# A change to a kernel

A Trainium2 kernel in Tile for eight cores. Each change is traced through the code before it is run; then its result is given, and at the end why.

## The inputs

From the reference program:

~~~python
kernel_name = 'mk_xattn_ffn_d1_seqx_r8_f8f17d'
~~~

The reference program's inputs, by name, type and shape, before any split over the cores:

~~~text
x: bfloat16 [2, 256, 256]
ctx_512: bfloat16 [2, 512, 64]
L0_xattn_Wq: bfloat16 [2048, 256]
L0_xattn_w_kc_q: bfloat16 [16, 128, 192]
L0_xattn_w_kc_kv: bfloat16 [16, 128, 64]
L0_xattn_W_qr: bfloat16 [16, 192, 64]
L0_xattn_W_kr: bfloat16 [16, 64, 64]
L0_xattn_Wo: bfloat16 [256, 2048]
L0_ffn_gate_weight: bfloat16 [32, 256]
L0_ffn_e_score_correction_bias: bfloat16 [32]
L0_ffn_w1: bfloat16 [32, 128, 256]
L0_ffn_w3: bfloat16 [32, 128, 256]
L0_ffn_w2: bfloat16 [32, 256, 128]
L0_ffn_ws1: bfloat16 [128, 256]
L0_ffn_ws3: bfloat16 [128, 256]
L0_ffn_ws2: bfloat16 [256, 128]
~~~

## The kernel

This version passes the check below.

~~~python
import numpy as np
import ml_dtypes
import concourse.bass as bass
from concourse import mybir
from concourse.kernels.custom_comms.mesh import (
    tile_mesh_allgather_device,
    tile_mesh_alltoall_device,
    tile_mesh_reducescatter_device,
)
BF = mybir.dt.bfloat16
F32 = mybir.dt.float32
ACT = mybir.ActivationFunctionType
ALU = mybir.AluOpType
AX = mybir.AxisListType
GROUPS = [list(range(8))]
ALL = ("core_a", "core_b", "hbm")
def input_shard_spec():
    return {
        "L0_xattn_Wq": (ALL, None),
        "L0_xattn_w_kc_q": (ALL, None, None),
        "L0_xattn_w_kc_kv": (ALL, None, None),
        "L0_xattn_W_qr": (ALL, None, None),
        "L0_xattn_W_kr": (ALL, None, None),
        "L0_xattn_Wo": (None, ALL),
        "L0_ffn_w1": (ALL, None, None),
        "L0_ffn_w3": (ALL, None, None),
        "L0_ffn_w2": (ALL, None, None),
    }
def _rope(length, dim):
    inv = (1.0 / (np.float32(10000.0) ** (np.arange(0, dim, 2, dtype=np.float32) / np.float32(dim)))).astype(np.float32)
    f = np.arange(length, dtype=np.float32)[:, None] * inv[None, :]
    return np.repeat(np.sin(f), 2, axis=-1), np.repeat(np.cos(f), 2, axis=-1)
def _q_tables():
    sin, cos = _rope(256, 192)
    s = (np.arange(4)[:, None] + 4 * np.arange(64)[None, :]).reshape(-1)
    c, z = cos[s].T, sin[s].T
    sp = np.concatenate([z[96:], -z[:96]], 0)
    t = np.stack(
        [c[:128], sp[:128], np.concatenate([c[128:], c[128:]], 0), np.concatenate([sp[128:], sp[128:]], 0)], 1
    )
    return t.astype(ml_dtypes.bfloat16)
def _k_tables():
    sin, cos = _rope(512, 64)
    sg = sin.copy()
    sg[:, :32] *= -1
    t = np.stack([cos.reshape(128, 4, 64), sg.reshape(128, 4, 64)], 1)
    return t.astype(ml_dtypes.bfloat16)
def kernel(tc, ins, outs):
    nc = tc.nc
    out = outs[0]
    V, S, G, P, T = nc.vector, nc.scalar, nc.gpsimd, nc.sync, nc.tensor
    x = ins["x"]
    xf = x.rearrange("b s d -> (b s) d")
    qt_d = nc.inline_tensor(_q_tables(), name="c_qt")
    oh = np.zeros((4, 4, 128), np.float32)
    for e in range(4):
        oh[e, e] = 1
    oh_d = nc.inline_tensor(oh.astype(ml_dtypes.bfloat16), name="c_oh")
    sel = np.zeros((128, 4, 64), np.float32)
    for q in range(128):
        for n in range(4):
            sel[q, n, 4 * (q % 16) + n] = 1
    ca_d = nc.inline_tensor(
        np.concatenate([np.eye(128, dtype=np.float32), sel.reshape(128, 256)], 1).astype(ml_dtypes.bfloat16), name="c_a"
    )
    kt_d = nc.inline_tensor(_k_tables(), name="c_kt")
    mf_d = nc.inline_tensor(
        np.concatenate(
            [np.eye(64, dtype=np.float32), np.broadcast_to(-np.arange(32, dtype=np.float32) * np.float32(1e-30), (64, 32))], 1
        ),
        name="c_mf",
    )
    E = mybir.EngineType
    with tc.sbuf_pool(name="sb", bufs=1) as sb, tc.psum_pool(name="ps", bufs=8) as ps, tc.manual_schedule(
        engines={E.PE, E.DVE, E.Activation, E.SP}
    ):
        cnt = [0]
        def bank(dt=F32):
            cnt[0] += 1
            return ps.tile([128, 512 if dt == F32 else 1024], dt, name=f"bank{cnt[0]}", tag="bank")
        def t_(shape, dt, name):
            return sb.tile(shape, dt, name=name)
        xt = t_([128, 4, 256], BF, "xt")
        ca = t_([128, 384], BF, "ca")
        idb = ca[:, 0:128]
        selb = ca[:, 128:384].rearrange("p (n t) -> p n t", n=4)
        kt = t_([128, 2, 4, 64], BF, "kt")
        wq = t_([128, 2, 256], BF, "wq")
        kcq = t_([128, 2, 192], BF, "kcq")
        ctx = t_([128, 2, 4, 64], BF, "ctx")
        wkr = t_([128, 2, 64], BF, "wkr")
        qt = t_([128, 4, 256], BF, "qt")
        wqa = t_([128, 2, 64], BF, "wqa")
        wqa2 = t_([128, 2, 64], BF, "wqa2")
        wqb = t_([128, 2, 64], BF, "wqb")
        kckv = t_([128, 2, 64], BF, "kckv")
        wo = t_([128, 2, 256], BF, "wo")
        w1 = t_([128, 4, 256], BF, "w1")
        w3 = t_([128, 4, 256], BF, "w3")
        w2 = t_([128, 4, 2, 128], BF, "w2")
        ws1 = t_([128, 256], BF, "ws1")
        ws3 = t_([128, 256], BF, "ws3")
        ws2 = t_([128, 2, 128], BF, "ws2")
        gw = t_([32, 256], BF, "gw")
        bias = t_([64, 32], BF, "bias")
        mf = t_([64, 96], F32, "mf")
        idf = mf[:, 0:64]
        tie = mf[:, 64:96]
        xres = t_([64, 256], BF, "xres")
        eps = t_([128, 1], F32, "eps")
        S.preload_act_table_set("natural_log_exp_and_others")
        Wqr = ins["L0_xattn_W_qr"].rearrange("h i r -> i h r")
        xv = xf.rearrange("(p n) d -> p n d", n=4)
        wkr_d = ins["L0_xattn_W_kr"].rearrange("h d r -> d h r")
        wu = t_([128, 512], BF, "wu")
        V.memset(wu[:], 0.0)
        V.memset(eps[:], 1e-5)
        one1 = t_([128, 1], BF, "one1")
        V.memset(one1[:], 1.0)
        on4 = t_([4, 4, 128], BF, "on4")
        P.dma_start(out=xt[:, 0:2, :], in_=xv[:, 0:2, :])
        P.dma_start(out=xt[:, 2:4, :], in_=xv[:, 2:4, :])
        P.dma_start(out=ca[:, 0:128], in_=ca_d[:, 0:128])
        P.dma_start(out=wq[:], in_=ins["L0_xattn_Wq"].rearrange("(h k) d -> k h d", h=2))
        P.dma_start(out=kcq[:], in_=ins["L0_xattn_w_kc_q"].rearrange("h k q -> k h q"))
        G.dma_start(out=wkr[0:64], in_=wkr_d)
        P.dma_start(out=ctx[:], in_=ins["ctx_512"].rearrange("b (p c) d -> p b c d", c=4))
        P.dma_start(out=kt[:], in_=kt_d[:, :, :, :])
        G.dma_start(out=wkr[64:128], in_=wkr_d)
        P.dma_start(out=wo[:], in_=ins["L0_xattn_Wo"].rearrange("(c p) f -> p c f", p=128))
        P.dma_start(out=qt[:], in_=qt_d[:, :, :])
        P.dma_start(out=kckv[:], in_=ins["L0_xattn_w_kc_kv"].rearrange("h k d -> k h d"))
        G.dma_start(out=wqa[:], in_=Wqr[0:128])
        G.dma_start(out=wqa2[0:96], in_=Wqr[96:192])
        G.dma_start(out=wqa2[96:128], in_=Wqr[0:32])
        for v, o in ((0, 128), (1, 32)):
            for h in range(2):
                P.dma_start(out=wqb[64 * h : 64 * h + 64, v, :], in_=Wqr[o : o + 64, h])
        P.dma_start(out=w1[:], in_=ins["L0_ffn_w1"].rearrange("e i d -> i e d"))
        P.dma_start(out=w3[:], in_=ins["L0_ffn_w3"].rearrange("e i d -> i e d"))
        P.dma_start(out=w2[:], in_=ins["L0_ffn_w2"].rearrange("e (p c) i -> p e c i", c=2))
        P.dma_start(out=on4[:], in_=oh_d[:, :, :])
        P.dma_start(out=gw[:], in_=ins["L0_ffn_gate_weight"][:, :])
        P.dma_start(out=bias[:], in_=ins["L0_ffn_e_score_correction_bias"][:].partition_broadcast(64))
        P.dma_start(out=mf[:], in_=mf_d[:, :])
        P.dma_start(out=ws1[:], in_=ins["L0_ffn_ws1"][:, :])
        P.dma_start(out=ws3[:], in_=ins["L0_ffn_ws3"][:, :])
        P.dma_start(out=ws2[:], in_=ins["L0_ffn_ws2"].rearrange("(p c) i -> p c i", c=2))
        P.dma_start(out=ca[:, 128:384], in_=ca_d[:, 128:384])
        pid = P.partition_id()
        P.dma_start(out=xres[:], in_=xf[bass.ds(pid * 64, 64), :])
        op8 = t_([128, 8, 8], BF, "op8")
        tile_mesh_allgather_device(tc, op8[:], wu[:, 0:8], "R P F -> S P R F", replica_groups=GROUPS)
        st = t_([128, 4, 6], F32, "st")
        mv = t_([128, 4, 2], F32, "mv")
        rstd = t_([128, 4], F32, "rstd")
        xh = t_([128, 4, 256], BF, "xh")
        xT = t_([128, 2, 4, 128], BF, "xT")
        qT = t_([128, 4, 128], BF, "qT")
        A = t_([128, 2, 3, 128], BF, "A")
        kv = t_([128, 2, 4, 64], BF, "kv")
        kr1 = t_([128, 2, 4, 64], BF, "kr1")
        kvT = t_([128, 2, 2, 128], BF, "kvT")
        krT = t_([128, 2, 2, 256], BF, "krT")
        def ln_stats(m):
            for n in (2 * m, 2 * m + 1):
                V.bn_stats(st[:, n, :], xt[:, n, :])
            for n in (2 * m, 2 * m + 1):
                V.bn_aggr(mv[:, n, :], st[:, n, :])
        def ln_rstd(m):
            sl = slice(2 * m, 2 * m + 2)
            S.activation(rstd[:, sl], mv[:, sl, 1], ACT.Ln, bias=eps[:])
            S.activation(rstd[:, sl], rstd[:, sl], ACT.Exp, scale=-0.5)
        def ln_apply(m):
            for n in (2 * m, 2 * m + 1):
                V.tensor_scalar(xh[:, n, :], xt[:, n, :], mv[:, n, 0:1], rstd[:, n : n + 1], ALU.subtract, ALU.mult)
        def x_transpose(m):
            b = bank(BF)
            bv = b[:, :512].rearrange("p (c n q) -> p c n q", c=2, n=2)
            for n in range(2):
                for c in range(2):
                    T.transpose(bv[:, c, n, :], xh[:, 2 * m + n, 128 * c : 128 * c + 128], idb)
            return bv
        def x_t_out(m, bv):
            V.tensor_copy(xT[:, :, 2 * m : 2 * m + 2, :], bv)
        def fold():
            for c in range(2):
                b = bank()
                bv = b[:, :384].rearrange("p (h q) -> p h q", h=2)
                for h in range(2):
                    T.matmul(bv[:, h, :], wq[:, h, 128 * c : 128 * c + 128], kcq[:, h, :], start=True, stop=True)
                S.copy(A[:, c, 0:2, :], bv[:, :, 0:128])
                S.copy(A[:, c, 2, :].rearrange("p (h q) -> p h q", h=2), bv[:, :, 128:192])
        bc = [128, 2, 4, 64]
        half = [128, 2, 4, 32]
        def kv_rot():
            for o, i in ((0, 32), (32, 0)):
                G.tensor_tensor(
                    kr1[:, :, :, o : o + 32],
                    ctx[:, :, :, i : i + 32],
                    kt[:, 1, :, o : o + 32].unsqueeze(1).to_broadcast(half),
                    ALU.mult,
                )
        def kv_mul():
            V.tensor_tensor(kv[:], ctx[:], kt[:, 0].unsqueeze(1).to_broadcast(bc), ALU.mult)
        def kv_add():
            V.tensor_tensor(kv[:], kv[:], kr1[:], ALU.add)
        def kv_transpose():
            b = bank(BF)
            bv = b[:, :512].rearrange("p (b c q) -> p b c q", b=2, c=2)
            for b_ in range(2):
                for ci in range(2):
                    T.transpose(bv[:, b_, ci, :], kv[:, b_, 2 * ci : 2 * ci + 2, :].rearrange("p c d -> p (c d)"), idb)
            V.tensor_copy(kvT[:], bv)
        def k_proj():
            kb = [bank(), bank()]
            for b_ in range(2):
                for cp in range(2):
                    T.matmul(
                        kb[cp][:, 256 * b_ : 256 * b_ + 256],
                        wkr[64 * cp : 64 * cp + 64].rearrange("p h r -> p (h r)"),
                        kvT[64 * cp : 64 * cp + 64, b_].rearrange("p c q -> p (c q)"),
                        start=True,
                        stop=True,
                    )
            return [k_[:].rearrange("p (b q) -> p b q", b=2) for k_ in kb]
        def q_big(m):
            xa = t_([128, 2, 2, 128], BF, f"xa{m}")
            xb = t_([128, 2, 128], BF, f"xb{m}")
            pa = bank()
            pav = pa[:].rearrange("p (n h q) -> p n h q", n=2, h=2)
            pb = bank()
            pbv = pb[:, :256].rearrange("p (n q) -> p n q", n=2)
            for h in range(2):
                for c in range(2):
                    T.matmul(
                        pav[:, :, h, :], A[:, c, h, :], xT[:, c, 2 * m : 2 * m + 2, :], start=(c == 0), stop=(c == 1)
                    )
            for c in range(2):
                T.matmul(pbv, A[:, c, 2, :], xT[:, c, 2 * m : 2 * m + 2, :], start=(c == 0), stop=(c == 1))
            return xa, xb, pav, pbv
        def q_big_out(xs):
            S.copy(xs[0][:], xs[2])
            S.copy(xs[1][:], xs[3])
        def rope_q(m, xs, k, dst):
            src, r = (xs[0], 4) if k < 2 else (xs[1], 2)
            o = t_([128, 2, r, 64], BF, f"rq{m}{k}")
            i = (
                src[:].rearrange("p n h (b q) -> p n (h b) q", b=2)
                if r == 4
                else src[:].rearrange("p n (b q) -> p n b q", b=2)
            )
            tab = qt[:, k, 128 * m : 128 * m + 128].rearrange("p (n q) -> p n q", n=2)
            eng = G if (m == 1 and k >= 2) else V
            eng.tensor_tensor(o[:], i, tab.unsqueeze(2).to_broadcast([128, 2, r, 64]), ALU.mult)
            dst.append(o)
        def q_proj(m, pr):
            pq = bank()
            pqv = pq[:, :256].rearrange("p (n q) -> p n q", n=2)
            for k, w in ((0, wqa), (1, wqa2)):
                av = pr[k][:].rearrange("p n (h b) q -> p n h (b q)", h=2)
                for h in range(2):
                    T.matmul(pqv[64 * h : 64 * h + 64], w[:, h, :], av[:, :, h, :], start=(k == 0), stop=False)
            for k in (2, 3):
                tv = pr[k][:].rearrange("p n b q -> p n (b q)")
                for h in range(2):
                    hs = slice(64 * h, 64 * h + 64)
                    T.matmul(pqv[hs], wqb[hs, k - 2, :], tv[hs], start=False, stop=(k == 3))
            return pqv
        def q_out(m, pqv):
            S.copy(qT[:, 2 * m : 2 * m + 2, :], pqv)
        PT = t_([128, 2, 4, 4, 128], BF, "PT")
        pr_ = t_([128, 8, 512], BF, "pr_")
        nm = t_([128, 8], F32, "nm")
        ssm = t_([128, 8], F32, "ssm")
        ri = t_([128, 8], F32, "ri")
        dg = t_([128, 2, 128], BF, "dg")
        ctxT = t_([128, 4, 128], BF, "ctxT")
        sps, stp, opb = {}, {}, {}
        def score(n):
            for h in range(2):
                sps[n, h] = bank()
            for b_ in range(2):
                for h in range(2):
                    T.matmul(
                        sps[n, h][64 * b_ : 64 * b_ + 64, :],
                        qT[64 * h : 64 * h + 64, n, 64 * b_ : 64 * b_ + 64],
                        krT[64 * h : 64 * h + 64, b_].rearrange("p c q -> p (c q)"),
                        start=True,
                        stop=True,
                    )
        def rmax(n, h):
            i = 2 * n + h
            V.reduce_max(nm[:, i : i + 1], sps[n, h][:], AX.X, negate=True)
        def pexp(n, h, sums=False):
            i = 2 * n + h
            kw = dict(accum_out=ssm[:, i : i + 1]) if sums else {}
            S.activation(pr_[:, i, :], sps[n, h][:], ACT.Exp, bias=nm[:, i : i + 1], **kw)
        def diag(n, h):
            i = 2 * n + h
            V.reciprocal(ri[:, i : i + 1], ssm[:, i : i + 1])
            V.tensor_scalar(dg[:, h, :], idb, ri[:, i : i + 1], None, ALU.mult)
        def p_t(n, h):
            b = stp[n, h] = bank(BF)
            for k in range(4):
                T.transpose(b[:, 128 * k : 128 * k + 128], pr_[:, 2 * n + h, 128 * k : 128 * k + 128], idb)
        def p_out(n, h, copy):
            copy(PT[:, h, :, n, :], stp[n, h][:, 0:512].rearrange("p (k q) -> p k q", k=4))
        def p_ts(n, h, nb):
            stp[n, h] = [bank() for _ in range(nb)]
            for k in range(4):
                r = 4 // nb
                T.matmul(
                    stp[n, h][k // r][:, 128 * (k % r) : 128 * (k % r) + 128],
                    pr_[:, 2 * n + h, 128 * k : 128 * k + 128],
                    dg[:, h, :],
                    start=True,
                    stop=True,
                )
        def p_outs(n, h, i, copy):
            r = 4 // len(stp[n, h])
            copy(PT[:, h, r * i : r * i + r, n, :], stp[n, h][i][:, 0 : 128 * r].rearrange("p (k q) -> p k q", k=r))
        def attn_v(n, sums=True):
            opb[n] = op = bank()
            for b_ in range(2):
                for k in range(4):
                    for h in range(2):
                        T.matmul(
                            op[64 * h : 64 * h + 64, 64 * b_ : 64 * b_ + 64],
                            kv[:, b_, 2 * (k % 2) + k // 2, :],
                            PT[:, h, k, n, 64 * b_ : 64 * b_ + 64],
                            start=(k == 0),
                            stop=(k == 3),
                        )
            if sums:
                for h in range(2):
                    for k in range(4):
                        T.matmul(op[:, 128 + h : 129 + h], PT[:, h, k, n, :], one1[:], start=(k == 0), stop=(k == 3))
        def ctx_out(n, copy):
            copy(ctxT[:, n, :], opb[n][:, 0:128])
        woT = t_([128, 2, 256], BF, "woT")
        N = t_([128, 256], BF, "N")
        def fold_o_t():
            b = bank(BF)
            bv = b[:, :512].rearrange("p (h c q) -> p h c q", h=2, c=2)
            for h in range(2):
                for c in range(2):
                    T.transpose(bv[:, h, c, :], wo[:, c, 128 * h : 128 * h + 128], idb)
            S.copy(woT[:], bv.rearrange("p h c q -> p h (c q)"))
        def fold_o():
            nb = bank()
            for h in range(2):
                T.matmul(nb[64 * h : 64 * h + 64, :256], kckv[:, h, :], woT[:, h, :], start=True, stop=True)
            S.copy(N[:], nb[:, :256])
        po = t_([128, 4, 256], BF, "po")
        pt0 = t_([128, 4, 256], F32, "pt0")
        def out_proj(n):
            b = [bank(), bank()]
            for h in range(2):
                T.matmul(
                    b[h][:, 0:256], ctxT[64 * h : 64 * h + 64, n, :], N[64 * h : 64 * h + 64, :], start=True, stop=True
                )
            return b
        def out_norm_a(n, b):
            i = 2 * n
            S.activation(pt0[:, n, :], b[0][:, 0:256], ACT.Copy, scale=ri[:, i : i + 1])
        def out_norm_b(n, b):
            i = 2 * n
            V.scalar_tensor_tensor(
                po[:, n, :], b[1][:, 0:256], ri[:, i + 1 : i + 2], pt0[:, n, :], ALU.mult, ALU.add
            )
        def recip(n):
            V.reciprocal(ri[:, 2 * n : 2 * n + 2], opb[n][:, 128:130])
        def out_proj_s(n):
            b = bank()
            T.matmul(b[:, 0:256], ctxT[:, n, :], N[:], start=True, stop=True)
            return b
        def exchange(m, dst, src):
            sl = slice(2 * m, 2 * m + 2)
            tile_mesh_alltoall_device(tc, dst[:, sl, :], src[:, sl, :], "R (S p) n d -> S (R p) n d", replica_groups=GROUPS)
        Vc, Sc = V.tensor_copy, S.copy
        def warm(k, n=512):
            b = bank()
            for _ in range(k):
                T.matmul(b[:, 0:n], wu[:, 0:128], wu[:, 0:n], start=True, stop=True)
        w1T = t_([128, 4, 2, 128], BF, "w1T")
        w3T = t_([128, 4, 2, 128], BF, "w3T")
        w2T = t_([128, 4, 256], BF, "w2T")
        wsT = t_([128, 2, 2, 128], BF, "wsT")
        ws2T = t_([128, 256], BF, "ws2T")
        gT = t_([128, 2, 32], F32, "gT")
        def w_in_t(src):
            b = bank(BF)
            bv = b[:].rearrange("p (e c q) -> p e c q", e=4, c=2)
            for e in range(4):
                for c in range(2):
                    T.transpose(bv[:, e, c, :], src[:, e, 128 * c : 128 * c + 128], idb)
            return bv
        def w2_t():
            b = bank(BF)
            bv = b[:].rearrange("p (e c q) -> p e c q", e=4, c=2)
            for e in range(4):
                for c in range(2):
                    T.transpose(bv[:, e, c, :], w2[:, e, c, :], idb)
            return bv
        def ws_t():
            b = bank(BF)
            bv = b[:, :768].rearrange("p (s c q) -> p s c q", s=3, c=2)
            for c in range(2):
                T.transpose(bv[:, 0, c, :], ws1[:, 128 * c : 128 * c + 128], idb)
                T.transpose(bv[:, 1, c, :], ws3[:, 128 * c : 128 * c + 128], idb)
                T.transpose(bv[:, 2, c, :], ws2[:, c, :], idb)
            return bv
        gsum = t_([32, 1], F32, "gsum")
        gc = t_([32, 256], F32, "gc")
        warm(8)
        ln_stats(0)
        ln_rstd(0)
        ln_stats(1)
        ln_rstd(1)
        fold()
        ln_apply(0)
        b0 = x_transpose(0)
        ln_apply(1)
        b1 = x_transpose(1)
        fold_o_t()
        kv_rot()
        kv_mul()
        x_t_out(0, b0)
        x_t_out(1, b1)
        kv_add()
        xs0 = q_big(0)
        q_big_out(xs0)
        kv_transpose()
        fold_o()
        xs1 = q_big(1)
        kb = k_proj()
        S.copy(xs1[0][:], xs1[2])
        pr0, pr1 = [], []
        for k in range(4):
            rope_q(0, xs0, k, pr0)
        Sc(krT[:, :, 1, :], kb[1])
        S.copy(xs1[1][:], xs1[3])
        pq = q_proj(0, pr0)
        Vc(krT[:, :, 0, :], kb[0])
        q_out(0, pq)
        for k in range(4):
            rope_q(1, xs1, k, pr1)
        score(0)
        score(1)
        rmax(0, 0)
        rmax(0, 1)
        pexp(0, 0)
        pq = q_proj(1, pr1)
        q_out(1, pq)
        pexp(0, 1)
        rmax(1, 0)
        p_t(0, 0)
        score(2)
        rmax(1, 1)
        pexp(1, 0)
        p_t(0, 1)
        pexp(1, 1)
        p_out(0, 0, Vc)
        score(3)
        rmax(2, 0)
        p_t(1, 0)
        p_out(0, 1, Vc)
        pexp(2, 0)
        rmax(2, 1)
        p_t(1, 1)
        p_out(1, 0, Vc)
        p_out(1, 1, Sc)
        rmax(3, 0)
        pexp(2, 1)
        p_t(2, 0)
        attn_v(0)
        rmax(3, 1)
        ctx_out(0, Sc)
        p_t(2, 1)
        pexp(3, 0, True)
        p_out(2, 0, Vc)
        attn_v(1)
        pexp(3, 1, True)
        diag(3, 0)
        p_out(2, 1, Vc)
        p_ts(3, 0, 1)
        ctx_out(1, Vc)
        recip(0)
        recip(1)
        ob0 = out_proj(0)
        attn_v(2)
        diag(3, 1)
        p_outs(3, 0, 0, Sc)
        out_norm_a(0, ob0)
        p_ts(3, 1, 2)
        out_norm_b(0, ob0)
        ob1 = out_proj(1)
        p_outs(3, 1, 0, Sc)
        p_outs(3, 1, 1, Vc)
        out_norm_a(1, ob1)
        ctx_out(2, Vc)
        attn_v(3, False)
        out_norm_b(1, ob1)
        ra = t_([128, 4, 256], BF, "ra")
        exchange(0, ra, po)
        ob2 = out_proj(2)
        recip(2)
        ctx_out(3, Vc)
        out_norm_a(2, ob2)
        ob3 = out_proj_s(3)
        out_norm_b(2, ob2)
        Sc(po[:, 3, :], ob3[:, 0:256])
        exchange(1, ra, po)
        w1p = w_in_t(w1)
        w3p = w_in_t(w3)
        V.reduce_sum(gsum[:], gw[:], AX.X)
        V.tensor_scalar(gsum[:], gsum[:], 1.0 / 256.0, None, ALU.mult)
        V.tensor_scalar(gc[:], gw[:], gsum[:], None, ALU.subtract)
        Vc(w1T[:], w1p)
        Sc(w3T[:], w3p)
        gtb = bank()
        for c in range(2):
            T.transpose(gtb[:, 32 * c : 32 * c + 32], gc[:, 128 * c : 128 * c + 128], idf[:32, :32])
        Vc(gT[:], gtb[:, :64].rearrange("p (c e) -> p c e", c=2))
        x2 = t_([64, 256], F32, "x2")
        xn = t_([64, 256], BF, "xn")
        st2 = t_([64, 6], F32, "st2")
        mv2 = t_([64, 2], F32, "mv2")
        rs2 = t_([64, 1], F32, "rs2")
        nrs = t_([64, 1], F32, "nrs")
        px_ = bank()
        px = px_[:64, :256]
        T.matmul(px, idb[:64, :64], xres[:], start=True, stop=False)
        warm(5)
        for n in range(4):
            T.matmul(px, selb[:, n, :], ra[:, n, :], start=False, stop=(n == 3))
        w2p = w2_t()
        warm(2)
        V.bn_stats(st2[:], px)
        V.bn_aggr(mv2[:], st2[:])
        S.activation(rs2[:], mv2[:, 1:2], ACT.Ln, bias=eps[:64])
        S.activation(rs2[:], rs2[:], ACT.Exp, scale=-0.5)
        V.tensor_scalar(xn[:], px, mv2[:, 0:1], rs2[:], ALU.subtract, ALU.mult)
        S.copy(x2[:], px)
        warm(2)
        V.tensor_scalar(nrs[:], rs2[:], -1.0, None, ALU.mult)
        xb_ = bank(BF)
        xbv = xb_[:, :128].rearrange("p (c t) -> p c t", c=2)
        for c in range(2):
            T.transpose(xbv[:, c, :], xn[:, 128 * c : 128 * c + 128], idb[:64, :64])
        xnT = t_([128, 2, 64], BF, "xnT")
        Vc(xnT[:].rearrange("p c (j q) -> p c j q", j=4), xbv.rearrange("p c (q j) -> p c j q", j=4))
        xall = t_([128, 8, 2, 64], BF, "xall")
        tile_mesh_allgather_device(tc, xall[:], xnT[:], "R P c t -> S P R c t", replica_groups=GROUPS)
        gb = bank()
        gbv = gb[:, :128].rearrange("p (c t) -> p c t", c=2)
        for c in range(2):
            T.transpose(gbv[:, c, :], x2[:, 128 * c : 128 * c + 128], idf)
        xF = t_([128, 2, 64], F32, "xF")
        Vc(xF[:], gbv)
        lg = bank()
        for c in range(2):
            T.matmul(lg[:64, :32], xF[:, c, :], gT[:, c, :], start=(c == 0), stop=(c == 1))
        sc = t_([64, 33], F32, "sc")
        sfc = t_([64, 32], F32, "sfc")
        m8 = t_([64, 4, 8], F32, "m8")
        gs = t_([64, 8], F32, "gs")
        g8 = t_([64, 8], F32, "g8")
        mk = t_([64, 33], F32, "mk")
        t8 = t_([64, 8], F32, "t8")
        sw = t_([64, 33], F32, "sw")
        ssum = t_([64, 1], F32, "ssum")
        cw = t_([64, 32], BF, "cw")
        G.memset(gs[:], -1e30)
        G.memset(sc[:, 32:33], 1e-20)
        G.memset(mk[:, 32:33], 1e30)
        S.activation(sc[:, 0:32], lg[:64, :32], ACT.Exp, scale=nrs[:])
        S.activation(sc[:, 0:32], sc[:, 0:32], ACT.Ln, bias=1.0)
        S.activation(sc[:, 0:32], sc[:, 0:32], ACT.Exp, scale=-1.0)
        S.preload_act_table(ACT.Silu)
        V.tensor_tensor(sfc[:], sc[:, 0:32], bias[:], ALU.add)
        for g in range(4):
            V.max(m8[:, g, :], sfc[:, 8 * g : 8 * g + 8])
        V.tensor_tensor(gs[:, 0:4], m8[:, :, 0], m8[:, :, 1], ALU.add)
        V.max(g8[:], gs[:])
        V.scalar_tensor_tensor(
            mk[:, 0:32].rearrange("p (g e) -> p g e", g=4),
            gs[:, 0:4].unsqueeze(2).to_broadcast([64, 4, 8]),
            g8[:, 1:2],
            sfc[:].rearrange("p (g e) -> p g e", g=4),
            ALU.is_ge,
            ALU.mult,
        )
        V.tensor_tensor(mk[:, 0:32], mk[:, 0:32], tie, ALU.add)
        V.max(t8[:], mk[:, 0:32])
        V.scalar_tensor_tensor(sw[:], mk[:], t8[:, 3:4], sc[:], ALU.is_ge, ALU.mult, accum_out=ssum[:])
        V.reciprocal(ssum[:], ssum[:])
        V.tensor_scalar(cw[:], sw[:, 0:32], ssum[:], 2.5, ALU.mult, ALU.mult)
        wsp = ws_t()
        for e in range(4):
            Sc(w2T[:, e, :].rearrange("p (q c) -> p c q", c=2), w2p[:, e])
        warm(4)
        xav = [xall[:, :, c, :] for c in range(2)]
        cbs = t_([128, 4, 512], BF, "cbs")
        hT = t_([128, 4, 4, 128], BF, "hT")
        t3 = t_([128, 4, 512], BF, "t3")
        sg = t_([128, 4, 512], BF, "sg")
        def up(e):
            gp = bank()
            upp = bank()
            for w, o in ((w1T, gp), (w3T, upp)):
                for c in range(2):
                    T.matmul(
                        o[:].rearrange("p (r t) -> p r t", r=8), w[:, e, c, :], xav[c], start=(c == 0), stop=(c == 1)
                    )
            S.activation(sg[:, e, :], gp[:], ACT.Silu)
            return upp
        def act_mul(e, upp):
            V.tensor_tensor(t3[:, e, :], sg[:, e, :], upp[:], ALU.mult)
        def spread(e):
            cp = bank()
            T.matmul(cp[:], on4[:, e, :], cl[:].rearrange("e r t -> e (r t)"), start=True, stop=True)
            if e == 0:
                return cp[:]
            S.copy(cbs[:, e, :], cp[:])
            return cbs[:, e, :]
        def weigh(e, w):
            V.tensor_tensor(
                hT[:, e].rearrange("p j (r q) -> p r j q", r=8),
                t3[:, e, :].rearrange("p (r j q) -> p r j q", r=8, j=4),
                w.rearrange("p (r j q) -> p r j q", r=8, j=4),
                ALU.mult,
            )
        u0 = up(0)
        Sc(wsT[:], wsp[:, 0:2])
        Sc(ws2T[:].rearrange("p (q c) -> p c q", c=2), wsp[:, 2])
        cb_ = bank(BF)
        T.transpose(cb_[:32, :64], cw[:], idb[:64, :64])
        cT = t_([32, 64], BF, "cT")
        Vc(cT[:].rearrange("p (j q) -> p j q", j=4), cb_[:32, :64].rearrange("p (q j) -> p j q", j=4))
        cl = t_([4, 8, 64], BF, "cl")
        tile_mesh_alltoall_device(tc, cl[:], cT[:], "R (S e) t -> S e R t", replica_groups=GROUPS)
        act_mul(0, u0)
        u1 = up(1)
        act_mul(1, u1)
        bs = bank()
        for k in range(2):
            for c in range(2):
                T.matmul(bs[:, 64 * k : 64 * k + 64], wsT[:, k, c, :], xnT[:, c, :], start=(c == 0), stop=(c == 1))
        ss = t_([128, 64], BF, "ss")
        S.activation(ss[:], bs[:, 0:64], ACT.Silu)
        hsn = t_([128, 64], BF, "hsn")
        V.tensor_tensor(
            hsn[:].rearrange("p (q j) -> p j q", j=4),
            ss[:].rearrange("p (j q) -> p j q", j=4),
            bs[:, 64:128].rearrange("p (j q) -> p j q", j=4),
            ALU.mult,
        )
        u2 = up(2)
        act_mul(2, u2)
        py_ = bank()
        py = py_[:64, :256]
        T.matmul(py, hsn[:], ws2T[:], start=True, stop=False)
        u3 = up(3)
        w_ = [spread(e) for e in range(4)]
        weigh(0, w_[0])
        act_mul(3, u3)
        for e in range(1, 4):
            weigh(e, w_[e])
        mo = t_([128, 4, 256], BF, "mo")
        bks = [bank() for _ in range(4)]
        for e in range(4):
            for j in range(4):
                T.matmul(bks[j][:, 0:256], hT[:, e, j, :], w2T[:, e, :], start=(e == 0), stop=(e == 3))
        for j in range(4):
            (Sc, Vc)[j % 2](mo[:, j, :], bks[j][:, 0:256])
        rb = t_([128, 4, 256], BF, "rb")
        tile_mesh_alltoall_device(tc, rb[:], mo[:], "R (S p) n d -> S (R p) n d", replica_groups=GROUPS)
        for n in range(4):
            T.matmul(py, selb[:, n, :], rb[:, n, :], start=False, stop=(n == 3))
        y = t_([64, 256], BF, "y")
        V.tensor_tensor(y[:], py, x2[:], ALU.add)
        fin = t_([64, 8, 256], BF, "fin")
        tile_mesh_allgather_device(tc, fin[:], y[:], "R P F -> S P R F", replica_groups=GROUPS)
        P.dma_start(out=out.rearrange("b s d -> (b s) d").rearrange("(r p) d -> p r d", p=64), in_=fin[:])
~~~

## The check

Each version is built for the chip and then run in the instruction-level simulator with its race detector on. The run must end, and the outputs must be finite and agree with the reference within bounds. A version can fail by a data race, a semaphore race, a deadlock, NaN or inf, wrong values, a read of memory that it has not written, or a refusal by the build. The simulator fills memory that was never written with NaN and refuses most reads of bytes that still belong to an earlier tile. Tile gives a tile its slot at its first write; tiles of one tag take their slots in the order in which the code first writes them, while other ready work may be reordered; a deadlock over slots is found when the kernel is built.

## Change 1, to the kernel above

~~~diff
--- before.py
+++ after.py
@@ -355,19 +355,23 @@
         po = t_([128, 4, 256], BF, "po")
         pt0 = t_([128, 4, 256], F32, "pt0")
         def out_proj(n):
-            b = [bank(), bank()]
+            b = bank()
             for h in range(2):
                 T.matmul(
-                    b[h][:, 0:256], ctxT[64 * h : 64 * h + 64, n, :], N[64 * h : 64 * h + 64, :], start=True, stop=True
+                    b[:, 256 * h : 256 * h + 256],
+                    ctxT[64 * h : 64 * h + 64, n, :],
+                    N[64 * h : 64 * h + 64, :],
+                    start=True,
+                    stop=True,
                 )
             return b
         def out_norm_a(n, b):
             i = 2 * n
-            S.activation(pt0[:, n, :], b[0][:, 0:256], ACT.Copy, scale=ri[:, i : i + 1])
+            S.activation(pt0[:, n, :], b[:, 0:256], ACT.Copy, scale=ri[:, i : i + 1])
         def out_norm_b(n, b):
             i = 2 * n
             V.scalar_tensor_tensor(
-                po[:, n, :], b[1][:, 0:256], ri[:, i + 1 : i + 2], pt0[:, n, :], ALU.mult, ALU.add
+                po[:, n, :], b[:, 256:512], ri[:, i + 1 : i + 2], pt0[:, n, :], ALU.mult, ALU.add
             )
         def recip(n):
             V.reciprocal(ri[:, 2 * n : 2 * n + 2], opb[n][:, 128:130])
@@ -411,8 +415,6 @@
                 T.transpose(bv[:, 1, c, :], ws3[:, 128 * c : 128 * c + 128], idb)
                 T.transpose(bv[:, 2, c, :], ws2[:, c, :], idb)
             return bv
-        gsum = t_([32, 1], F32, "gsum")
-        gc = t_([32, 256], F32, "gc")
         warm(8)
         ln_stats(0)
         ln_rstd(0)
@@ -481,70 +483,74 @@
         pexp(3, 0, True)
         p_out(2, 0, Vc)
         attn_v(1)
+        ob0 = out_proj(0)
         pexp(3, 1, True)
+        recip(0)
         diag(3, 0)
+        out_norm_a(0, ob0)
         p_out(2, 1, Vc)
         p_ts(3, 0, 1)
         ctx_out(1, Vc)
-        recip(0)
         recip(1)
-        ob0 = out_proj(0)
         attn_v(2)
+        ob1 = out_proj(1)
         diag(3, 1)
         p_outs(3, 0, 0, Sc)
-        out_norm_a(0, ob0)
+        out_norm_a(1, ob1)
         p_ts(3, 1, 2)
         out_norm_b(0, ob0)
-        ob1 = out_proj(1)
         p_outs(3, 1, 0, Sc)
+        ctx_out(2, Vc)
+        recip(2)
         p_outs(3, 1, 1, Vc)
-        out_norm_a(1, ob1)
-        ctx_out(2, Vc)
-        attn_v(3, False)
         out_norm_b(1, ob1)
+        ob2 = out_proj(2)
         ra = t_([128, 4, 256], BF, "ra")
         exchange(0, ra, po)
-        ob2 = out_proj(2)
-        recip(2)
+        attn_v(3, False)
+        out_norm_a(2, ob2)
         ctx_out(3, Vc)
-        out_norm_a(2, ob2)
         ob3 = out_proj_s(3)
         out_norm_b(2, ob2)
         Sc(po[:, 3, :], ob3[:, 0:256])
         exchange(1, ra, po)
         w1p = w_in_t(w1)
         w3p = w_in_t(w3)
-        V.reduce_sum(gsum[:], gw[:], AX.X)
-        V.tensor_scalar(gsum[:], gsum[:], 1.0 / 256.0, None, ALU.mult)
-        V.tensor_scalar(gc[:], gw[:], gsum[:], None, ALU.subtract)
+        w2p = w2_t()
+        wsp = ws_t()
+        gtb = bank(BF)
+        for c in range(2):
+            T.transpose(gtb[:, 32 * c : 32 * c + 32], gw[:, 128 * c : 128 * c + 128], idb[:32, :32])
         Vc(w1T[:], w1p)
         Sc(w3T[:], w3p)
-        gtb = bank()
-        for c in range(2):
-            T.transpose(gtb[:, 32 * c : 32 * c + 32], gc[:, 128 * c : 128 * c + 128], idf[:32, :32])
-        Vc(gT[:], gtb[:, :64].rearrange("p (c e) -> p c e", c=2))
-        x2 = t_([64, 256], F32, "x2")
+        for e in range(4):
+            Vc(w2T[:, e, :].rearrange("p (q c) -> p c q", c=2), w2p[:, e])
+        Sc(wsT[:], wsp[:, 0:2])
+        Sc(ws2T[:].rearrange("p (q c) -> p c q", c=2), wsp[:, 2])
+        S.mul(gT[:], gtb[:, :64].rearrange("p (c e) -> p c e", c=2), 0.5)
+        xc = t_([64, 256], F32, "xc")
         xn = t_([64, 256], BF, "xn")
         st2 = t_([64, 6], F32, "st2")
         mv2 = t_([64, 2], F32, "mv2")
         rs2 = t_([64, 1], F32, "rs2")
-        nrs = t_([64, 1], F32, "nrs")
         px_ = bank()
         px = px_[:64, :256]
         T.matmul(px, idb[:64, :64], xres[:], start=True, stop=False)
-        warm(5)
         for n in range(4):
             T.matmul(px, selb[:, n, :], ra[:, n, :], start=False, stop=(n == 3))
-        w2p = w2_t()
-        warm(2)
         V.bn_stats(st2[:], px)
         V.bn_aggr(mv2[:], st2[:])
         S.activation(rs2[:], mv2[:, 1:2], ACT.Ln, bias=eps[:64])
+        V.tensor_scalar(xc[:], px, mv2[:, 0:1], None, ALU.subtract)
         S.activation(rs2[:], rs2[:], ACT.Exp, scale=-0.5)
-        V.tensor_scalar(xn[:], px, mv2[:, 0:1], rs2[:], ALU.subtract, ALU.mult)
-        S.copy(x2[:], px)
-        warm(2)
-        V.tensor_scalar(nrs[:], rs2[:], -1.0, None, ALU.mult)
+        S.preload_act_table(ACT.Silu)
+        V.tensor_scalar(xn[:], xc[:], rs2[:], None, ALU.mult)
+        gb = bank()
+        gbv = gb[:, :128].rearrange("p (c t) -> p c t", c=2)
+        for c in range(2):
+            T.transpose(gbv[:, c, :], xc[:, 128 * c : 128 * c + 128], idf)
+        xF = t_([128, 2, 64], F32, "xF")
+        Vc(xF[:], gbv)
         xb_ = bank(BF)
         xbv = xb_[:, :128].rearrange("p (c t) -> p c t", c=2)
         for c in range(2):
@@ -553,12 +559,6 @@
         Vc(xnT[:].rearrange("p c (j q) -> p c j q", j=4), xbv.rearrange("p c (q j) -> p c j q", j=4))
         xall = t_([128, 8, 2, 64], BF, "xall")
         tile_mesh_allgather_device(tc, xall[:], xnT[:], "R P c t -> S P R c t", replica_groups=GROUPS)
-        gb = bank()
-        gbv = gb[:, :128].rearrange("p (c t) -> p c t", c=2)
-        for c in range(2):
-            T.transpose(gbv[:, c, :], x2[:, 128 * c : 128 * c + 128], idf)
-        xF = t_([128, 2, 64], F32, "xF")
-        Vc(xF[:], gbv)
         lg = bank()
         for c in range(2):
             T.matmul(lg[:64, :32], xF[:, c, :], gT[:, c, :], start=(c == 0), stop=(c == 1))
@@ -575,11 +575,12 @@
         G.memset(gs[:], -1e30)
         G.memset(sc[:, 32:33], 1e-20)
         G.memset(mk[:, 32:33], 1e30)
-        S.activation(sc[:, 0:32], lg[:64, :32], ACT.Exp, scale=nrs[:])
-        S.activation(sc[:, 0:32], sc[:, 0:32], ACT.Ln, bias=1.0)
-        S.activation(sc[:, 0:32], sc[:, 0:32], ACT.Exp, scale=-1.0)
-        S.preload_act_table(ACT.Silu)
-        V.tensor_tensor(sfc[:], sc[:, 0:32], bias[:], ALU.add)
+        bh = t_([64, 32], F32, "bh")
+        G.tensor_scalar(bh[:], bias[:], 0.5, None, ALU.add)
+        th = t_([64, 32], F32, "th")
+        S.activation(th[:], lg[:64, :32], ACT.Tanh, scale=rs2[:])
+        V.scalar_tensor_tensor(sfc[:], th[:], 0.5, bh[:], ALU.mult, ALU.add)
+        G.tensor_scalar(sc[:, 0:32], th[:], 0.5, 0.5, ALU.mult, ALU.add)
         for g in range(4):
             V.max(m8[:, g, :], sfc[:, 8 * g : 8 * g + 8])
         V.tensor_tensor(gs[:, 0:4], m8[:, :, 0], m8[:, :, 1], ALU.add)
@@ -597,10 +598,6 @@
         V.scalar_tensor_tensor(sw[:], mk[:], t8[:, 3:4], sc[:], ALU.is_ge, ALU.mult, accum_out=ssum[:])
         V.reciprocal(ssum[:], ssum[:])
         V.tensor_scalar(cw[:], sw[:, 0:32], ssum[:], 2.5, ALU.mult, ALU.mult)
-        wsp = ws_t()
-        for e in range(4):
-            Sc(w2T[:, e, :].rearrange("p (q c) -> p c q", c=2), w2p[:, e])
-        warm(4)
         xav = [xall[:, :, c, :] for c in range(2)]
         cbs = t_([128, 4, 512], BF, "cbs")
         hT = t_([128, 4, 4, 128], BF, "hT")
@@ -633,8 +630,7 @@
                 ALU.mult,
             )
         u0 = up(0)
-        Sc(wsT[:], wsp[:, 0:2])
-        Sc(ws2T[:].rearrange("p (q c) -> p c q", c=2), wsp[:, 2])
+        u1 = up(1)
         cb_ = bank(BF)
         T.transpose(cb_[:32, :64], cw[:], idb[:64, :64])
         cT = t_([32, 64], BF, "cT")
@@ -642,7 +638,7 @@
         cl = t_([4, 8, 64], BF, "cl")
         tile_mesh_alltoall_device(tc, cl[:], cT[:], "R (S e) t -> S e R t", replica_groups=GROUPS)
         act_mul(0, u0)
-        u1 = up(1)
+        u2 = up(2)
         act_mul(1, u1)
         bs = bank()
         for k in range(2):
@@ -657,16 +653,16 @@
             bs[:, 64:128].rearrange("p (j q) -> p j q", j=4),
             ALU.mult,
         )
-        u2 = up(2)
         act_mul(2, u2)
+        u3 = up(3)
+        w_ = [spread(0)]
+        w_.append(spread(1))
         py_ = bank()
         py = py_[:64, :256]
         T.matmul(py, hsn[:], ws2T[:], start=True, stop=False)
-        u3 = up(3)
-        w_ = [spread(e) for e in range(4)]
-        weigh(0, w_[0])
         act_mul(3, u3)
-        for e in range(1, 4):
+        w_ += [spread(2), spread(3)]
+        for e in range(4):
             weigh(e, w_[e])
         mo = t_([128, 4, 256], BF, "mo")
         bks = [bank() for _ in range(4)]
@@ -680,7 +676,7 @@
         for n in range(4):
             T.matmul(py, selb[:, n, :], rb[:, n, :], start=False, stop=(n == 3))
         y = t_([64, 256], BF, "y")
-        V.tensor_tensor(y[:], py, x2[:], ALU.add)
+        V.scalar_tensor_tensor(y[:], py, mv2[:, 0:1], xc[:], ALU.add, ALU.add)
         fin = t_([64, 8, 256], BF, "fin")
         tile_mesh_allgather_device(tc, fin[:], y[:], "R P F -> S P R F", replica_groups=GROUPS)
         P.dma_start(out=out.rearrange("b s d -> (b s) d").rearrange("(r p) d -> p r d", p=64), in_=fin[:])
~~~

### Trace

1. The hunks in order.
 - `out_proj`: two banks become one; head 0 goes to columns 0:256, head 1 to 256:512, and `out_norm_a`/`out_norm_b` follow.
 - `gsum` and `gc` go.
 - Attention tail: `out_proj(0..2)`, `recip`, `out_norm_a` and `attn_v(3, False)` move.
 - `w2_t`, `ws_t` and their copies move up. `gtb` becomes a BF bank fed from `gw`, and `gT` is scaled by 0.5.
 - `x2` becomes the centred `xc`, `nrs` goes, some `warm` calls go, and the `gb`/`xF` block moves up.
 - Gate: Exp/Ln/Exp becomes one Tanh with `bh` and `th`; two GPSIMD `tensor_scalar` calls are added.
 - FFN: `up`, `spread` and `weigh` are reordered.
 - Tail: `y` becomes `py + mv2 + xc`.

2. `out_proj`, shapes. For h=0 the operands are `ctxT[0:64, n, :]` (K=64, M=128) and `N[0:64, :]` (256 columns), written to `b[:, 0:256]`. For h=1 they are `ctxT[64:128, n, :]` and `N[64:128, :]`, written to `b[:, 256:512]`. The two outputs total 512 fp32, or 2048 bytes, exactly one bank. Does the second `start=True` harm the first half? It clears the bits of the whole bank but no data, and each half is a single matmul with nothing accumulated later. That question closes.

3. `out_proj`, placement in the array. The h=0 operands start at partition 0 and use rows 0-63; the h=1 operands start at partition 64 and use rows 64-127. These are two different row tiles. Both outputs cover partitions 0-127, so both touch all four quadrants, and now both touch one bank. Can the two run at once? The Trainium skill's page on TensorE says that matmuls in distinct row groups run concurrently, with starts about 4 ns apart. Each streams 256 columns, about 107 ns warm, so they overlap almost wholly.

4. Is anything between them? They are consecutive PE instructions of one loop body, with no read, wait or other instruction between. Both wait for `ctx_out`, `N` and the bank's slot, so the second has nothing of its own to wait for. Tile orders two TensorE writes by queue position alone, which does not keep different row tiles apart in one bank. The skill's PSUM page says that different row tiles cannot access one bank at the same time, and that two such writes of one tiling mode in one bank and quadrant raise a collision at four or more fp32 columns. Disjoint columns do not help, since the unit is bank by quadrant. Here there are 256 columns. This is a PSUM bank conflict.

5. Comparison with the other half-height matmuls, to test the reading. `score` writes row tile h to `sps[n, h]`, a bank per row tile. `k_proj` writes row tile `cp` to `kb[cp]`, again a bank per row tile. `q_proj` for k=2,3 uses rows `hs` but writes partitions `hs`, so its two row tiles land in different quadrants. `px` mixes rows 0-63 with full-height matmuls, whose rows overlap. `attn_v` and `fold_o` use full height and split columns. Only the new `out_proj` puts disjoint row tiles over the same quadrants of a single bank. It does so for n=0, 1 and 2.

6. Attention order. `out_proj(0)` reads `ctxT[:, 0]`, written by `ctx_out(0, Sc)` before `attn_v(1)`. `recip(0)` reads `opb[0][:, 128:130]`, written by `attn_v(0)`, and precedes `out_norm_a(0)`. `out_proj(1)` follows `ctx_out(1, Vc)`; `recip(1)` precedes `out_norm_a(1)`. `ctx_out(2)` and `recip(2)` follow `attn_v(2)` and precede `out_proj(2)` and `out_norm_a(2)`. `diag(3, h)` writes `ri` columns 6 and 7, apart from columns 0-5. `exchange(0)` reads `po[:, 0:2]` after `out_norm_b(0)` and `out_norm_b(1)`. All reads have earlier writers.

7. Slots in the attention tail. Around `p_ts(3, 0, 1)` the live banks can be the two `sps[3, *]`, `stp[2,0]`, `stp[2,1]`, op0, op1, ob0 and the new one: eight. The next, op2, needs one free: `p_out(2, 0, Vc)` and `pexp(3, 0)` depend only on earlier PE work, so one comes. ob0 is freed by `out_norm_b(0, ob0)`, which waits for nothing later on PE than its slot users need. No cycle.

8. Slots before the gate. w1p, w3p, w2p, wsp, gtb, px, gb and xb make eight; `lg` is the ninth. The first five are freed by copies that need only those transposes, so no cycle. In the FFN: gp0, upp0, gp1, upp1, cb, gp2, upp2, bs are eight; u3 then takes gp0's slot after Silu. upp0 is freed by `act_mul(0)`, behind the `cT` copy, whose transpose PE has already issued. `spread(0)` is held until `weigh(0)`, after `act_mul(3)`, whose inputs PE wrote earlier; py, that bank and four `bks` fit.

9. Gate arithmetic. `xc` is centred, so its dot product with raw `gw` equals the uncentred row with the centred gate. With `gT` halved and `scale=rs2`, Tanh yields tanh(z/2), and 0.5·th+0.5 is the sigmoid. `sfc` is 0.5·th+bias+0.5. Does a GPSIMD operand touch PSUM? `bh`, `bias`, `th` and `sc` are all SBUF, so it does not. `sc[:, 32:33]` still has its memset writer.

10. Transposes. `gtb` is BF and `gw` is BF, with `idb[:32, :32]`; both use rows 0-31, one row tile, and pair widths are even. `gb` is F32 from F32 `xc`. The final `scalar_tensor_tensor` has one PSUM input, `py`, and restores px as mean plus `xc`. These close at their types.

11. Weighing. Slots, names and arithmetic hold, so the build and values give no earlier fault. The merged bank in `out_proj` is met at `out_proj(0)`, on every schedule, because the pair is adjacent on PE with disjoint rows. The forecast is a PSUM bank conflict between the two head matmuls, reported as a race. What remains uncertain is whether the detector treats row-tile concurrency as such.

Verdict before the run: it fails with a data race (chance of passing: 14 in 100).

### Result

The version failed with a data race.

~~~text
concourse.bass_interp.WorkerRaceCondition: Worker process crashed during simulation: 1 (exit code 1), 2 (exit code 1), 3 (exit code 1), 4 (exit code 1), 5 (exit code 1), 6 (exit code 1), 7 (exit code 1), 8 (exit code 1)
Worker 1 raised bass_rust.PsumBankConflict: PSUM bank conflict (core 0): PE WRITE(bank33_462) and the earlier PE WRITE(bank33_462) both use PSUM bank 7, partitions 0-31, and nothing orders them: the earlier instruction is PE instruction #302 and engine PE is only synchronized with PE instructions through #244. PSUM collision: two Tensor Engine matmuls from different row tiles (stationary operands at SBUF partitions 0 and 64, tiling mode 64x128) write the same PSUM bank quadrant (partitions 0-127 and 0-127) without ordering. The PE array runs different row tiles of one tiling mode concurrently; [cut]
Prior Instruction I-463 :  PE Matmult out=[dt.float32@bank33_462_set:[[512, 128], [1, 256]]] in=[dt.bfloat16@N_193_set:[[256, 64], [1, 256]], dt.bfloat16@ctxT_191_set:[[512, 64], [1, 128]]] start_tensor_calc=True stop_tensor_calc=True tile_size=(64, 128) tile_position=(0, 0) ldweights=False  layer=timed_kernel
Current Instruction I-464 :  PE Matmult out=[dt.float32@bank33_462_set+256:[[512, 128], [1, 256]]] in=[dt.bfloat16@N_193_set+16384:[[256, 64], [1, 256]], dt.bfloat16@ctxT_191_set+32768:[[512, 64], [1, 128]]] start_tensor_calc=True stop_tensor_calc=True tile_size=(64, 128) tile_position=(64, 0) ldweights=False  update:S[PE_88]+=2 layer=timed_kernel
Prior Instruction Traceback:
File "kernel.py", line 486, in kernel
ob0 = out_proj(0)
File "kernel.py", line 360, in out_proj
T.matmul(
~~~

## Trying a fix

Steps 3 and 4 found this fault. I-463 and I-464 are the two head matmuls of `out_proj(0)`, with stationary operands at partitions 0 and 64 in mode 64x128; both write `bank33_462`, PSUM bank 7, without ordering. Step 5 extends it to n=1 and 2. Each head needs its own bank.

~~~diff
--- before.py
+++ after.py
@@ -356,8 +356,8 @@
         pt0 = t_([128, 4, 256], F32, "pt0")
         def out_proj(n):
-            b = bank()
+            b = [bank(), bank()]
             for h in range(2):
                 T.matmul(
-                    b[:, 256 * h : 256 * h + 256],
+                    b[h][:, 0:256],
                     ctxT[64 * h : 64 * h + 64, n, :],
                     N[64 * h : 64 * h + 64, :],
@@ -368,9 +368,9 @@
         def out_norm_a(n, b):
             i = 2 * n
-            S.activation(pt0[:, n, :], b[:, 0:256], ACT.Copy, scale=ri[:, i : i + 1])
+            S.activation(pt0[:, n, :], b[0][:, 0:256], ACT.Copy, scale=ri[:, i : i + 1])
         def out_norm_b(n, b):
             i = 2 * n
             V.scalar_tensor_tensor(
-                po[:, n, :], b[:, 256:512], ri[:, i + 1 : i + 2], pt0[:, n, :], ALU.mult, ALU.add
+                po[:, n, :], b[1][:, 0:256], ri[:, i + 1 : i + 2], pt0[:, n, :], ALU.mult, ALU.add
             )
         def recip(n):
~~~

The disjoint row tiles no longer share a bank. Three more banks pass through the eight slots, but each head-1 bank is freed by `out_norm_b`. At `p_ts(3, 1, 2)` only the head-1 bank of n=1 is held by later PE work, at `attn_v(3, False)` only that of n=2, so no slot cycle appears. The new attention order stays. The remaining risk is a fault in the gate or the FFN that the early stop hid. Chance of passing: 84 in 100.

The patched version passed the check.

The run confirms that one bank per head cures the race, and that the new attention order, gate and FFN pass the check with it; the patched version was not run on a chip. It adds no ordering. It gives up the `out_proj` hunk, the merge of both heads into one bank, and keeps the rest of the change. The try's sentence "Each head needs its own bank" is stricter than the rule: the two heads could also share the bank if the second write waited for the first to complete.

## Why change 1 failed

The deciding rule stands in the Trainium skill's PSUM page: different row tiles of one tiling mode run at once and may not write one bank quadrant unordered, whatever columns they use. Before the change, `b = [bank(), bank()]` gave each of them its own bank.

The fault is real on a chip too: the same page records error 1004, measured for such writes at four or more fp32 columns.

The trace in hindsight. Steps 3 and 4 decided it, and step 5 is right that `score` and `k_proj` give each row tile its own bank.

Step 7 is false in part: "the live banks can be the two `sps[3, *]`, `stp[2,0]`, `stp[2,1]`, op0, op1, ob0 and the new one". op0's last reader, `recip(0)`, precedes `diag(3, 0)`, whose output `p_ts(3, 0, 1)` reads, so op0 is already free when `p_ts(3, 0, 1)` writes its bank. The same holds for `sps[3, 0]`, whose last reader `pexp(3, 0)` writes the sums that `diag(3, 0)` needs, and for `stp[2,0]`, whose reader `p_out(2, 0, Vc)` stands before `diag(3, 0)`. The count of eight is too high; the no-cycle finding stands.

The result settles the doubt in step 11: the detector does treat row-tile concurrency as a conflict. The patched version sends three more banks through the eight slots and still builds and passes; it leaves the gate unchanged, so the closing of step 9 stood under this check.

To carry over. When a change merges two PSUM tiles into one bank, check the start partitions of each matmul's stationary operand: if they fall in different row tiles of one tiling mode and the outputs share a quadrant, disjoint columns do not protect them, and the writes need separate banks or an ordering between them.
